# Pacing the Pool engine's row gathers with a scratch memset after each indirect DMA

A Trainium2 kernel in raw Bass, reviewed for correctness before it was run.

## The reference

~~~python
import numpy as np
import jax
import jax.numpy as jnp
def _softmax(x, axis=-1):
    return jax.nn.softmax(x, axis=axis)
def _gelu(x):
    return jax.nn.gelu(x, approximate=True)
def _silu(x):
    return jax.nn.silu(x)
def _sigmoid(x):
    return jax.nn.sigmoid(x)
def _layernorm(x, axis=-1, eps=1e-05):
    m = jnp.mean(x, axis=axis, keepdims=True)
    v = jnp.var(x, axis=axis, keepdims=True)
    return (x - m) / jnp.sqrt(v + eps)
def _scatter_add(tgt, idx, src, axis=0):
    return tgt.at[idx].add(src)
def _segment_sum(src, seg, n):
    return jax.ops.segment_sum(src, seg, n)
kernel_name = 'mk_dlrm_tower_d1_rec_r8_ef8a60'
def setup_inputs(seed: int=0):
    np.random.seed(seed)
    _w = jnp.asarray
    def _rec_inputs():
        import jax
        import jax.numpy as jnp
        _tk = jax.random.key(seed)
        dense_ctx = jax.random.normal(jax.random.fold_in(_tk, 190), (2048, 16), jnp.float32)
        ids = jnp.stack([jax.random.randint(jax.random.fold_in(_tk, 200 + f), (2048,), 0, v, jnp.int32) for f, v in enumerate([125000, 12500, 12500, 1250, 1250, 125000, 12500, 12500, 1000, 125000, 12500, 12500, 1000, 1000, 1250, 12500, 1000, 12500, 1250, 1000, 1000, 1250, 1000, 1250, 1000, 1250, 1000, 1000, 1000, 1250, 1250, 1000])], axis=1)
        tbl_0 = 0.05 * jax.random.normal(jax.random.fold_in(_tk, 500 + 0), (125000, 64), jnp.float32)
        tbl_1 = 0.05 * jax.random.normal(jax.random.fold_in(_tk, 500 + 1), (12500, 64), jnp.float32)
        tbl_2 = 0.05 * jax.random.normal(jax.random.fold_in(_tk, 500 + 2), (12500, 64), jnp.float32)
        tbl_3 = 0.05 * jax.random.normal(jax.random.fold_in(_tk, 500 + 3), (1250, 64), jnp.float32)
        tbl_4 = 0.05 * jax.random.normal(jax.random.fold_in(_tk, 500 + 4), (1250, 64), jnp.float32)
        tbl_5 = 0.05 * jax.random.normal(jax.random.fold_in(_tk, 500 + 5), (125000, 64), jnp.float32)
        tbl_6 = 0.05 * jax.random.normal(jax.random.fold_in(_tk, 500 + 6), (12500, 64), jnp.float32)
        tbl_7 = 0.05 * jax.random.normal(jax.random.fold_in(_tk, 500 + 7), (12500, 64), jnp.float32)
        tbl_8 = 0.05 * jax.random.normal(jax.random.fold_in(_tk, 500 + 8), (1000, 64), jnp.float32)
        tbl_9 = 0.05 * jax.random.normal(jax.random.fold_in(_tk, 500 + 9), (125000, 64), jnp.float32)
        tbl_10 = 0.05 * jax.random.normal(jax.random.fold_in(_tk, 500 + 10), (12500, 64), jnp.float32)
        tbl_11 = 0.05 * jax.random.normal(jax.random.fold_in(_tk, 500 + 11), (12500, 64), jnp.float32)
        tbl_12 = 0.05 * jax.random.normal(jax.random.fold_in(_tk, 500 + 12), (1000, 64), jnp.float32)
        tbl_13 = 0.05 * jax.random.normal(jax.random.fold_in(_tk, 500 + 13), (1000, 64), jnp.float32)
        tbl_14 = 0.05 * jax.random.normal(jax.random.fold_in(_tk, 500 + 14), (1250, 64), jnp.float32)
        tbl_15 = 0.05 * jax.random.normal(jax.random.fold_in(_tk, 500 + 15), (12500, 64), jnp.float32)
        tbl_16 = 0.05 * jax.random.normal(jax.random.fold_in(_tk, 500 + 16), (1000, 64), jnp.float32)
        tbl_17 = 0.05 * jax.random.normal(jax.random.fold_in(_tk, 500 + 17), (12500, 64), jnp.float32)
        tbl_18 = 0.05 * jax.random.normal(jax.random.fold_in(_tk, 500 + 18), (1250, 64), jnp.float32)
        tbl_19 = 0.05 * jax.random.normal(jax.random.fold_in(_tk, 500 + 19), (1000, 64), jnp.float32)
        tbl_20 = 0.05 * jax.random.normal(jax.random.fold_in(_tk, 500 + 20), (1000, 64), jnp.float32)
        tbl_21 = 0.05 * jax.random.normal(jax.random.fold_in(_tk, 500 + 21), (1250, 64), jnp.float32)
        tbl_22 = 0.05 * jax.random.normal(jax.random.fold_in(_tk, 500 + 22), (1000, 64), jnp.float32)
        tbl_23 = 0.05 * jax.random.normal(jax.random.fold_in(_tk, 500 + 23), (1250, 64), jnp.float32)
        tbl_24 = 0.05 * jax.random.normal(jax.random.fold_in(_tk, 500 + 24), (1000, 64), jnp.float32)
        tbl_25 = 0.05 * jax.random.normal(jax.random.fold_in(_tk, 500 + 25), (1250, 64), jnp.float32)
        tbl_26 = 0.05 * jax.random.normal(jax.random.fold_in(_tk, 500 + 26), (1000, 64), jnp.float32)
        tbl_27 = 0.05 * jax.random.normal(jax.random.fold_in(_tk, 500 + 27), (1000, 64), jnp.float32)
        tbl_28 = 0.05 * jax.random.normal(jax.random.fold_in(_tk, 500 + 28), (1000, 64), jnp.float32)
        tbl_29 = 0.05 * jax.random.normal(jax.random.fold_in(_tk, 500 + 29), (1250, 64), jnp.float32)
        tbl_30 = 0.05 * jax.random.normal(jax.random.fold_in(_tk, 500 + 30), (1250, 64), jnp.float32)
        tbl_31 = 0.05 * jax.random.normal(jax.random.fold_in(_tk, 500 + 31), (1000, 64), jnp.float32)
        _rk = jax.random.fold_in(_tk, 7)
        W_top1 = 0.0441942 * jax.random.normal(jax.random.fold_in(_tk, 801), (512, 512), jnp.float32)
        W_top2 = 0.0441942 * jax.random.normal(jax.random.fold_in(_tk, 802), (512, 256), jnp.float32)
        W_top3 = 0.0625 * jax.random.normal(jax.random.fold_in(_tk, 803), (256, 1), jnp.float32)
        b_top1 = jnp.zeros((512,), jnp.float32)
        b_top2 = jnp.zeros((256,), jnp.float32)
        return (dense_ctx, ids, tbl_0, tbl_1, tbl_2, tbl_3, tbl_4, tbl_5, tbl_6, tbl_7, tbl_8, tbl_9, tbl_10, tbl_11, tbl_12, tbl_13, tbl_14, tbl_15, tbl_16, tbl_17, tbl_18, tbl_19, tbl_20, tbl_21, tbl_22, tbl_23, tbl_24, tbl_25, tbl_26, tbl_27, tbl_28, tbl_29, tbl_30, tbl_31, W_top1, b_top1, W_top2, b_top2, W_top3)
    dense_ctx, ids, tbl_0, tbl_1, tbl_2, tbl_3, tbl_4, tbl_5, tbl_6, tbl_7, tbl_8, tbl_9, tbl_10, tbl_11, tbl_12, tbl_13, tbl_14, tbl_15, tbl_16, tbl_17, tbl_18, tbl_19, tbl_20, tbl_21, tbl_22, tbl_23, tbl_24, tbl_25, tbl_26, tbl_27, tbl_28, tbl_29, tbl_30, tbl_31, W_top1, b_top1, W_top2, b_top2, W_top3 = _rec_inputs()
    def _L0_rec_setup():
        import jax, jax.numpy as jnp
        import numpy as np
        B, F, E = (512, 32, 64)
        P = F * (F - 1) // 2
        key = jax.random.key(seed)
        k1, k2 = jax.random.split(key)
        x = jax.random.normal(k1, (B, F, E), dtype=jnp.float32)
        kernel = jax.random.normal(k2, (E, P, E), dtype=jnp.float32) * 0.05
        return {'x': x, 'kernel': kernel}
    _L0_rec_all = _L0_rec_setup()
    _L0_rec_in = {k: v for k, v in _L0_rec_all.items() if k in ('kernel',)}
    del _L0_rec_all
    return {'dense_ctx': dense_ctx, 'ids': ids, 'tbl_0': tbl_0, 'tbl_1': tbl_1, 'tbl_2': tbl_2, 'tbl_3': tbl_3, 'tbl_4': tbl_4, 'tbl_5': tbl_5, 'tbl_6': tbl_6, 'tbl_7': tbl_7, 'tbl_8': tbl_8, 'tbl_9': tbl_9, 'tbl_10': tbl_10, 'tbl_11': tbl_11, 'tbl_12': tbl_12, 'tbl_13': tbl_13, 'tbl_14': tbl_14, 'tbl_15': tbl_15, 'tbl_16': tbl_16, 'tbl_17': tbl_17, 'tbl_18': tbl_18, 'tbl_19': tbl_19, 'tbl_20': tbl_20, 'tbl_21': tbl_21, 'tbl_22': tbl_22, 'tbl_23': tbl_23, 'tbl_24': tbl_24, 'tbl_25': tbl_25, 'tbl_26': tbl_26, 'tbl_27': tbl_27, 'tbl_28': tbl_28, 'tbl_29': tbl_29, 'tbl_30': tbl_30, 'tbl_31': tbl_31, 'W_top1': W_top1, 'b_top1': b_top1, 'W_top2': W_top2, 'b_top2': b_top2, 'W_top3': W_top3, 'L0_rec_kernel': _L0_rec_in['kernel']}
def reference(dense_ctx, ids, tbl_0, tbl_1, tbl_2, tbl_3, tbl_4, tbl_5, tbl_6, tbl_7, tbl_8, tbl_9, tbl_10, tbl_11, tbl_12, tbl_13, tbl_14, tbl_15, tbl_16, tbl_17, tbl_18, tbl_19, tbl_20, tbl_21, tbl_22, tbl_23, tbl_24, tbl_25, tbl_26, tbl_27, tbl_28, tbl_29, tbl_30, tbl_31, W_top1, b_top1, W_top2, b_top2, W_top3, L0_rec_kernel):
    import jax
    import jax.numpy as jnp
    def _L0_rec_ref(x, kernel):
        import jax, jax.numpy as jnp
        import numpy as np
        B, F, E = (512, 32, 64)
        P = F * (F - 1) // 2
        nf = x.shape[1]
        row_idx, col_idx = np.triu_indices(nf, k=1)
        p = x[:, row_idx, :]
        q = x[:, col_idx, :]
        kp = jnp.einsum('bpe,fpe,bpf->bp', p, kernel, q)
        return kp
    e = jnp.stack([tbl_0[ids[:, 0]], tbl_1[ids[:, 1]], tbl_2[ids[:, 2]], tbl_3[ids[:, 3]], tbl_4[ids[:, 4]], tbl_5[ids[:, 5]], tbl_6[ids[:, 6]], tbl_7[ids[:, 7]], tbl_8[ids[:, 8]], tbl_9[ids[:, 9]], tbl_10[ids[:, 10]], tbl_11[ids[:, 11]], tbl_12[ids[:, 12]], tbl_13[ids[:, 13]], tbl_14[ids[:, 14]], tbl_15[ids[:, 15]], tbl_16[ids[:, 16]], tbl_17[ids[:, 17]], tbl_18[ids[:, 18]], tbl_19[ids[:, 19]], tbl_20[ids[:, 20]], tbl_21[ids[:, 21]], tbl_22[ids[:, 22]], tbl_23[ids[:, 23]], tbl_24[ids[:, 24]], tbl_25[ids[:, 25]], tbl_26[ids[:, 26]], tbl_27[ids[:, 27]], tbl_28[ids[:, 28]], tbl_29[ids[:, 29]], tbl_30[ids[:, 30]], tbl_31[ids[:, 31]]], axis=1)
    z = _L0_rec_ref(e, L0_rec_kernel)
    z = z.reshape(z.shape[0], -1)
    h = jnp.concatenate([z, dense_ctx], axis=1)
    h = jnp.maximum(h @ W_top1 + b_top1, 0.0)
    h = jnp.maximum(h @ W_top2 + b_top2, 0.0)
    y = h @ W_top3
    return y
_drawn_inputs = setup_inputs
def setup_inputs(seed=0):
    import zlib
    import numpy as np
    out = dict(_drawn_inputs(seed))
    spreads = {'b_top1': (0.0, 0.1), 'b_top2': (0.0, 0.1)}
    factors = {'tbl_0': 6.413,
     'tbl_1': 5.931,
     'tbl_2': 5.79,
     'tbl_3': 5.841,
     'tbl_4': 4.74,
     'tbl_5': 6.029,
     'tbl_6': 5.631,
     'tbl_7': 5.011,
     'tbl_8': 5.646,
     'tbl_9': 5.807,
     'tbl_10': 5.564,
     'tbl_11': 5.427,
     'tbl_12': 5.258,
     'tbl_13': 5.173,
     'tbl_14': 5.735,
     'tbl_15': 5.652,
     'tbl_16': 5.334,
     'tbl_17': 5.952,
     'tbl_18': 5.013,
     'tbl_19': 5.405,
     'tbl_20': 5.226,
     'tbl_21': 5.622,
     'tbl_22': 5.976,
     'tbl_23': 5.897,
     'tbl_24': 5.938,
     'tbl_25': 5.478,
     'tbl_26': 5.614,
     'tbl_27': 5.534,
     'tbl_28': 5.855,
     'tbl_29': 5.589,
     'tbl_30': 5.66,
     'tbl_31': 6.04}
    for name, (base, spread) in spreads.items():
        noise = np.random.default_rng([zlib.crc32(name.encode()), seed]).standard_normal(out[name].shape)
        drawn = base * np.exp(spread * noise) if base else spread * noise
        out[name] = jnp.asarray(drawn.astype(out[name].dtype))
    for name, factor in factors.items():
        out[name] = (out[name] * factor).astype(out[name].dtype)
    return out
~~~

## The kernel before

This version passed the check below.

~~~python
import itertools
from contextlib import ExitStack
import concourse.bass as bass
from concourse import mybir
F32 = mybir.dt.float32
I32 = mybir.dt.int32
ALU = mybir.AluOpType
ACT = mybir.ActivationFunctionType
B, F, E = 2048, 32, 64
DENSE, H1, H2 = 16, 512, 256
P = 128
N = 512
TILES = N // P
CHUNKS = B // N
SEGMENTS = ((0, 0, 2), (0, 2, 4), (1, 0, 4), (2, 0, 4), (3, 0, 4))
PAIRS = F // 2
KEPT = 4
ROW_RING = 4
XT_RING = 22
Y_RING = 3
PRODUCT_RING = 4
BATCH_RING = 4
Z_RING = 4
SPECIALS = PAIRS // 4
BATCH_Q = tuple(range(KEPT, PAIRS))
MIXED = 4
SPECIAL_BEHIND = {5: 0, 8: 1, 12: 2}
GRAIN = 4
DVE_SHARE = (8, 6, 6, 6, 6)
BURSTS = (
    "050201 300000 120400 310000 210300 420200 500100 220500 400100 300203 400100 400200 460501 300200",
    "420300 320200 420200 400100 420300 600000 300400 420100 320100 300100 500000 323610T 424300 412300",
    "412200 511000 400100 310010 412300 411300 402400 411100 411400 411300 401401 401200 400200 401300",
    "420100 421300 420100 400200 420100 401500 411301 401301T 411400 412100 412400 402300 411400 400110",
    "411400 410010 411201 401500 402320 410010 423300 402000 411300 411300 401400T 411300 401200 412300",
    "411300 411430 402300 401410 413300 401300 401400 411100 402400 400000 502000 300000T",
)
def chunk(g):
    return SEGMENTS[g][0]
def tiles(g):
    return range(SEGMENTS[g][1], SEGMENTS[g][2])
def half(g):
    return len(tiles(g)) < TILES
def columns(g):
    return slice(SEGMENTS[g][1] * P, SEGMENTS[g][2] * P)
def first_of(c):
    return min(g for g in range(len(SEGMENTS)) if chunk(g) == c)
def last_of(c):
    return max(g for g in range(len(SEGMENTS)) if chunk(g) == c)
def stored_duos():
    duos = []
    for q in range(1, PAIRS):
        duos += [("block", s, q) for s in range(q)]
        if q % 4 == 3:
            duos.append(("special", q // 4, None))
    return duos
def duo_order():
    duos = []
    for q in range(1, PAIRS):
        own = [("block", s, q) for s in range(q) if s >= KEPT or q not in BATCH_Q]
        if 1 < q < KEPT:
            own[0:2] = own[1], own[0]
        if q in SPECIAL_BEHIND:
            own.append(("special", SPECIAL_BEHIND[q], None))
        elif q == PAIRS - 1:
            own.insert(4, ("special", SPECIALS - 1, None))
        duos += own
    return duos
STORED = stored_duos()
PLACE = {duo: d for d, duo in enumerate(STORED)}
DUO = duo_order()
DUOS = len(DUO)
QUADS = DUOS // 2
Z_QUADS = P // 8
Z_BANKS = -(-QUADS // Z_QUADS)
LAST_ROWS = 2 * (QUADS - (Z_BANKS - 1) * Z_QUADS)
PIECES = [(0, 4)] + [(d, d + 8) for d in range(4, len(STORED), 8)]
LAYERS = ([(1, n, kb) for n in range(4) for kb in range(4)] + [(2, n, kb) for n in range(2) for kb in range(4)]
          + [(3, 0, kb) for kb in range(2)])
GROUPS = 7
BANK_ENDS = [min(QUADS, Z_QUADS * (kb + 1)) - 1 for kb in range(Z_BANKS)]
def top_pair(duo):
    return duo[2] if duo[0] == "block" else 4 * duo[1] + 3
def units_of(g, quad):
    pair = (2 * quad, 2 * quad + 1)
    if half(g) and all(DUO[a][0] == "block" for a in pair):
        return [("quad", g, quad)]
    return [("duo", g, a) for a in pair]
def unit_duos(unit):
    return (unit[2],) if unit[0] == "duo" else (2 * unit[2], 2 * unit[2] + 1)
def burst_order(bursts):
    units = [unit for g in range(len(SEGMENTS)) for quad in range(QUADS) for unit in units_of(g, quad)]
    pairs = [(g, q) for g in range(len(SEGMENTS)) for q in range(PAIRS)]
    steps, layers, batches, quads, towers = [], [], [], [], 0
    def take(queue, count):
        assert count <= len(queue)
        taken = queue[:count]
        del queue[:count]
        return taken
    def turn(count):
        turned = take(pairs, count)
        batches.extend([("batch", g, q, t) for g, q in turned if q in BATCH_Q for t in tiles(g)])
        while turned:
            g, q = turned[0]
            together = 2 if turned[1:2] == [(g, q + 1)] and (chunk(g) * PAIRS + q + 1) % XT_RING else 1
            steps.append(("turn", g, tuple(q for _, q in take(turned, together))))
    for burst in bursts:
        duos, turns, before, fill, behind, late = map(int, burst[:6])
        for unit in take(units, duos):
            steps.append(unit)
            if unit[0] == "quad" or unit[2] % 2:
                quads.append((unit[1], unit_duos(unit)[-1] // 2))
        steps += take(layers, before)
        turn(turns)
        if burst[6:]:
            steps.append(("turn_batch", towers))
            towers += 1
        steps += take(batches, fill)
        steps += take(layers, behind)
        turn(late)
        for g, quad in take(quads, len(quads)):
            if quad == (Z_BANKS - 1) * Z_QUADS:
                steps.append(("mix", g))
            steps.append(("sum", g, quad))
            if quad == QUADS - 1 and g == last_of(chunk(g)) and chunk(g) < CHUNKS - 1:
                layers += [("layer", chunk(g)) + piece for piece in LAYERS]
    assert not (units or pairs or batches or layers or quads) and towers == CHUNKS
    return steps
ORDER = burst_order(" ".join(BURSTS).split())
UNIT = [step for step in ORDER if step[0] in ("duo", "quad", "batch", "turn", "turn_batch")]
UNIT_OF = {step: g for g, step in enumerate(UNIT)}
TURN_OF = {(unit[1], q): g for g, unit in enumerate(UNIT) if unit[0] == "turn" for q in unit[2]}
DUO_UNIT = {(unit[1], a): unit for unit in UNIT if unit[0] in ("duo", "quad") for a in unit_duos(unit)}
PRODUCT = [unit for unit in UNIT if unit[0] in ("duo", "quad")]
PRODUCT_OF = {unit: n for n, unit in enumerate(PRODUCT)}
SUM_OF = {step[1:]: n for n, step in enumerate(step for step in ORDER if step[0] == "sum")}
BATCH = [unit for unit in UNIT if unit[0] == "batch"]
BATCH_OF = {unit: n for n, unit in enumerate(BATCH)}
DVE_SUMS = {unit for n, unit in enumerate(BATCH) if n % DVE_SHARE[unit[1]] == 1}
VECTOR_SUMS = list(itertools.accumulate(unit in DVE_SUMS for unit in BATCH))
def field_pair(duo, bank, half):
    kind, s, q = duo
    if kind == "block":
        return 2 * q + bank, 2 * s + half
    a, b, c, d = range(4 * s, 4 * s + 4)
    if bank:
        return (2 * b + 1, 2 * b) if half else (2 * a + 1, 2 * a)
    return (2 * c, 2 * c + 1) if half else (2 * d, 2 * d + 1)
def z_rows():
    def batch_pairs(q):
        return [(i, 2 * q + bank) for bank in range(2) for i in range(2 * KEPT)]
    rows = []
    for kb in range(Z_BANKS):
        for r in range(P):
            column_tile, s, half = r // 32, r % 32 // 2, r % 2
            quad = kb * Z_QUADS + s
            if quad < QUADS:
                duo = DUO[2 * quad + column_tile // 2]
                rows.append(tuple(sorted(field_pair(duo, column_tile % 2, half))))
            else:
                mixed = batch_pairs(BATCH_Q[column_tile]) + [4 * column_tile + i for i in range(4)]
                rows.append(mixed[r % 32 - LAST_ROWS])
    for q in BATCH_Q[MIXED:]:
        rows += batch_pairs(q)
    return rows
def dlrm_tower(nc, ids, tables, pair_kernel, dense, w1, b1, w2, b2, w3, out):
    with ExitStack() as ctx:
        def psum(name, shape):
            return ctx.enter_context(nc.psum_tensor(name, shape, F32))
        def sem(name):
            return ctx.enter_context(nc.semaphore(name))
        def sb(name, shape, dt=F32):
            return ctx.enter_context(nc.sbuf_tensor(name, shape, dt))
        kernel_sb = sb("kernel_sb", [P, len(STORED), 2 * E])
        xt = sb("xt", [P, XT_RING, N])
        special = sb("special", [P, 2, N])
        kept_rows = sb("kept_rows", [P, 2, TILES, 2 * KEPT, E])
        rows = sb("rows", [P, ROW_RING, TILES, 2, E])
        products = sb("products", [P, PRODUCT_RING, 2, N])
        batch_products = sb("batch_products", [P, BATCH_RING, 2, 2 * KEPT, E])
        z_batch = sb("z_batch", [P, TILES, 2, P])
        z_turned = sb("z_turned", [P, N])
        z_sb = sb("z_sb", [P, Z_RING, N])
        w1_sb = sb("w1_sb", [P, 4, H1])
        w2_sb = sb("w2_sb", [P, 4, H2])
        w3_sb = sb("w3_sb", [P, 2, 32])
        b1_sb = sb("b1_sb", [P, 4])
        b2_sb = sb("b2_sb", [P, 2])
        h1_sb = sb("h1_sb", [P, 4, N])
        h2_sb = sb("h2_sb", [P, 2, N])
        idx = sb("idx", [P, B // P, F], I32)
        identity = sb("identity", [P, P])
        selector = sb("selector", [P, 62])
        y_ps = [psum(f"y_ps{i}", [P, 2, N]) for i in range(Y_RING)]
        sum_ps = psum("sum_ps", [P, N])
        layer_ps = psum("layer_ps", [P, N])
        ids_landed = [sem(f"ids_landed{i}") for i in range(2)]
        kept_landed = [[sem(f"kept_landed{lane}_{q}") for q in range(KEPT)] for lane in range(2)]
        rows_landed = [[sem(f"rows_landed{lane}_{i}") for i in range(ROW_RING)] for lane in range(2)]
        identity_cleared = sem("identity_cleared")
        identity_made = sem("identity_made")
        selector_cleared = sem("selector_cleared")
        selector_made = sem("selector_made")
        z_cleared = sem("z_cleared")
        kernel_landed = [sem(f"kernel_landed{i}") for i in range(len(PIECES))]
        weights_landed = sem("weights_landed")
        dense_landed = sem("dense_landed")
        special_landed = sem("special_landed")
        unit_ready = sem("unit_ready")
        unit_done = sem("unit_done")
        quad_summed = sem("quad_summed")
        batch_summed = {"vector": sem("batch_summed_dve"), "scalar": sem("batch_summed_act")}
        mixed = sem("mixed")
        bank_kept = sem("bank_kept")
        layer_ready = sem("layer_ready")
        layer_kept = sem("layer_kept")
        out_written = sem("out_written")
        def slot_of(g, q):
            return (chunk(g) * PAIRS + q) % XT_RING
        def x_of(g, q):
            return xt[:, slot_of(g, q), columns(g)]
        def rows_of(g, q, t):
            if q < KEPT:
                return kept_rows[:, chunk(g) % 2, t, 2 * q:2 * q + 2]
            return rows[:, (q - KEPT) % ROW_RING, t]
        def lane(g):
            return int(SEGMENTS[g][1] > 0)
        def landed(g, q):
            return kept_landed[lane(g)][q] if q < KEPT else rows_landed[lane(g)][(q - KEPT) % ROW_RING]
        def landings(g, q):
            uses, own = (1, 1) if q < KEPT else ((PAIRS - KEPT) // ROW_RING, (q - KEPT) // ROW_RING + 1)
            before = sum(len(tiles(i)) for i in range(g) if lane(i) == lane(g))
            return 2 * 16 * (uses * before + own * len(tiles(g)))
        def z_of(c, kb):
            return z_sb[:, (c * Z_BANKS + kb) % Z_RING] if kb < Z_BANKS else z_turned[:]
        def batch_sums(unit):
            n = BATCH_Q.index(unit[2])
            if n < MIXED:
                return z_batch[:, unit[3], 0, 32 * n + LAST_ROWS:32 * n + LAST_ROWS + 16]
            return z_batch[:, unit[3], 1, 16 * (n - MIXED):16 * (n - MIXED) + 16]
        def half_place(a):
            return int(DUO[a][1] > DUO[a ^ 1][1])
        def product_of(g, a):
            unit = DUO_UNIT[g, a]
            first = half_place(a) * (N // 2) if unit[0] == "quad" else 0
            return PRODUCT_OF[unit] % PRODUCT_RING, slice(first, first + len(tiles(g)) * P)
        def batch_owner(unit):
            return "vector" if unit in DVE_SUMS else "scalar"
        def batches_summed(owner, upto):
            by_vector = VECTOR_SUMS[upto]
            return by_vector if owner == "vector" else upto + 1 - by_vector
        def last_batch(g, blocks):
            return max(n for n, unit in enumerate(BATCH) if unit[1] == g and unit[2] in blocks)
        def tower_bank(c, layer, n):
            if c < CHUNKS - 1 or layer == 3:
                return layer_ps[:]
            return y_ps[n // 2][:, n % 2] if layer == 1 else y_ps[2][:, n]
        def out_row(c):
            return 32 * (c % 4)
        def group(c, layer, n):
            return c * GROUPS + {1: n, 2: 4 + n, 3: 6}[layer]
        block = ctx.enter_context(nc.Block())
        @block.gpsimd
        def _(pool):
            nc.gpsimd.memset(identity[:], 0.0).then_inc(identity_cleared, 1)
            pool.wait_ge(identity_cleared, 1)
            nc.gpsimd.affine_select(out=identity[:], in_=identity[:], compare_op=ALU.not_equal, fill=1.0, base=0,
                                    pattern=[[-1, P]], channel_multiplier=1).then_inc(identity_made, 1)
            for g in range(len(SEGMENTS)):
                c, before = chunk(g), first_of(chunk(g)) - 1
                if g == 0:
                    pool.wait_ge(ids_landed[0], 16)
                elif g == first_of(1):
                    pool.wait_ge(ids_landed[1], 16)
                for q in range(PAIRS):
                    if q < KEPT and c >= 2:
                        pool.wait_ge(unit_done, max(UNIT_OF[unit] for unit in BATCH if chunk(unit[1]) == c - 2) + 1)
                    elif q >= KEPT + ROW_RING:
                        pool.wait_ge(unit_ready, TURN_OF[g, q - ROW_RING] + 1)
                    elif q >= KEPT and c:
                        pool.wait_ge(unit_ready, TURN_OF[before, q - ROW_RING + PAIRS - KEPT] + 1)
                    for h in range(2):
                        j = 2 * q + h
                        for t in tiles(g):
                            n = c * TILES + t
                            pool.indirect_dma_start(rows_of(g, q, t)[:, h, :], None, tables[j],
                                                    bass.IndirectOffsetOnAxis(ap=idx[:, n, j:j + 1], axis=0)
                                                    ).then_inc(landed(g, q), 16)
        @block.sync
        def _(sp):
            sp.dma_start(idx[:, 0:TILES], ids[:, 0:TILES]).then_inc(ids_landed[0], 16)
            for p, (lo, hi) in enumerate(PIECES):
                sp.dma_start(kernel_sb[:, lo:hi, :], pair_kernel[:, lo:hi, :]).then_inc(kernel_landed[p], 16)
                if p == 3:
                    sp.dma_start(idx[:, TILES:], ids[:, TILES:]).then_inc(ids_landed[1], 16)
            for dst, src in ((w1_sb, w1), (w2_sb, w2), (w3_sb, w3), (b1_sb, b1), (b2_sb, b2)):
                sp.dma_start(dst[:], src).then_inc(weights_landed, 16)
            def place_dense(c):
                first = c * TILES
                for m in range(4):
                    sp.dma_start(z_batch[:, :, 0, 32 * m + 32 - 4:32 * m + 32],
                                 dense[:, first:first + TILES, 4 * m:4 * m + 4]).then_inc(dense_landed, 16)
            def place_special(g, u):
                n = g * SPECIALS + u
                if n:
                    before = DUO_UNIT[(n - 1) // SPECIALS, DUO.index(("special", (n - 1) % SPECIALS, None))]
                    sp.wait_ge(unit_done, UNIT_OF[before] + 1)
                sp.wait_ge(unit_done, TURN_OF[g, 4 * u + 3] + 1)
                low, high, cols = slice(0, E), slice(E, P), columns(g)
                sp.dma_start(special[low, 1, cols], x_of(g, 4 * u)[low, :]).then_inc(special_landed, 16)
                sp.dma_start(special[high, 1, cols], x_of(g, 4 * u + 1)[low, :]).then_inc(special_landed, 16)
                sp.dma_start(special[high, 0, cols], x_of(g, 4 * u + 2)[high, :]).then_inc(special_landed, 16)
                sp.dma_start(special[low, 0, cols], x_of(g, 4 * u + 3)[high, :]).then_inc(special_landed, 16)
            def write_out(c):
                sp.wait_ge(layer_kept, group(c, 3, 0) + 1)
                row = out_row(c)
                sp.dma_start(out[:, c * N:c * N + N], z_turned[row:row + 1, :]).then_inc(out_written, 16)
            sp.wait_ge(z_cleared, 1)
            place_dense(0)
            for step in ORDER:
                if step[0] == "turn":
                    for q in step[2]:
                        if q % 4 == 3:
                            place_special(step[1], q // 4)
                elif step[0] == "mix" and step[1] == last_of(chunk(step[1])) and chunk(step[1]) < CHUNKS - 1:
                    sp.wait_ge(mixed, step[1] + 1)
                    place_dense(chunk(step[1]) + 1)
                elif step == ("layer", step[1]) + LAYERS[-1]:
                    write_out(step[1])
            write_out(CHUNKS - 1)
            sp.wait_ge(out_written, CHUNKS * 16)
        @block.tensor
        def _(pe):
            low, high = slice(0, E), slice(E, P)
            def turn_half(into, rows_of_tile, part):
                return nc.tensor.transpose(into, rows_of_tile[part, :], identity[part, part])
            def turn(y, g, pairs):
                for n, q in enumerate(pairs):
                    pe.wait_ge(landed(g, q), landings(g, q))
                    for m, t in enumerate(tiles(g)):
                        x, place = rows_of(g, q, t).rearrange("p h e -> p (h e)"), (n * len(tiles(g)) + m) * E
                        turn_half(y[:, 0, place:place + E], x, low)
                        last = turn_half(y[:, 1, place:place + E], x, high)
                last.then_inc(unit_ready, 1)
            def wait_for_batches(g, blocks):
                upto = last_batch(g, blocks)
                pe.wait_ge(batch_summed["scalar"], batches_summed("scalar", upto))
                if batches_summed("vector", upto):
                    pe.wait_ge(batch_summed["vector"], batches_summed("vector", upto))
            def turn_batch(y, c):
                for g in range(first_of(c), last_of(c) + 1):
                    wait_for_batches(g, BATCH_Q)
                for t in range(TILES):
                    turn_half(y[:, 0, t * E:t * E + E], z_batch[:, t, 1, :], low)
                    last = turn_half(y[:, 1, t * E:t * E + E], z_batch[:, t, 1, :], high)
                last.then_inc(unit_ready, 1)
            def mix(g):
                pe.wait_ge(bank_kept, (g + 1) * Z_BANKS - 1)
                wait_for_batches(g, BATCH_Q[:MIXED])
                pe.wait_ge(dense_landed, (chunk(g) + 1) * 4 * 16)
                pe.wait_ge(z_cleared, 1)
                for t in tiles(g):
                    last = nc.tensor.matmul(sum_ps[:, t * P:(t + 1) * P], z_batch[:, t, 0, :], identity[:],
                                            start=(t == tiles(g)[0]), stop=False)
                last.then_inc(mixed, 1)
            def duo(y, g, a):
                kind, s, q = DUO[a]
                d, y = PLACE[DUO[a]], y[:, :, 0:len(tiles(g)) * P]
                if kind == "block":
                    nc.tensor.matmul(y[:, 0, :], kernel_sb[low, d, :], x_of(g, q)[low, :], start=True, stop=True)
                    last = nc.tensor.matmul(y[:, 1, :], kernel_sb[high, d, :], x_of(g, q)[high, :], start=True, stop=True)
                else:
                    nc.tensor.matmul(y[low, 0, :], kernel_sb[low, d, low], x_of(g, 4 * s + 3)[low, :], start=True, stop=True)
                    nc.tensor.matmul(y[low, 1, :], kernel_sb[high, d, low], x_of(g, 4 * s)[high, :], start=True, stop=True)
                    nc.tensor.matmul(y[high, 0, :], kernel_sb[low, d, high], x_of(g, 4 * s + 2)[low, :],
                                     start=True, stop=True)
                    last = nc.tensor.matmul(y[high, 1, :], kernel_sb[high, d, high], x_of(g, 4 * s + 1)[high, :],
                                            start=True, stop=True)
                last.then_inc(unit_ready, 1)
            def quad(y, g, number):
                for a in (2 * number, 2 * number + 1):
                    d, q, place = PLACE[DUO[a]], DUO[a][2], slice(half_place(a) * (N // 2), half_place(a) * (N // 2) + N // 2)
                    nc.tensor.matmul(y[:, 0, place], kernel_sb[low, d, :], x_of(g, q)[low, :], start=True, stop=True)
                    last = nc.tensor.matmul(y[:, 1, place], kernel_sb[high, d, :], x_of(g, q)[high, :], start=True, stop=True)
                last.then_inc(unit_ready, 1)
            def batch(y, g, q, t):
                d, samples = PLACE["block", 0, q], slice(t * P, t * P + P)
                x = xt[:, slot_of(g, q), samples]
                nc.tensor.matmul(y[:, 0, :], x[low, :],
                                 kernel_sb[low, d:d + KEPT, :].rearrange("p d f -> p (d f)"), start=True, stop=True)
                nc.tensor.matmul(y[:, 1, :], x[high, :],
                                 kernel_sb[high, d:d + KEPT, :].rearrange("p d f -> p (d f)"),
                                 start=True, stop=True).then_inc(unit_ready, 1)
            def add_up(g, quad):
                pe.wait_ge(unit_done, UNIT_OF[DUO_UNIT[g, 2 * quad + 1]] + 1)
                kb, s = quad // Z_QUADS, quad % Z_QUADS
                if s == 0 and g * Z_BANKS + kb >= 1:
                    pe.wait_ge(bank_kept, g * Z_BANKS + kb)
                last_bank = kb == Z_BANKS - 1
                for m in range(4):
                    slot, place = product_of(g, 2 * quad + m // 2)
                    last = nc.tensor.matmul(sum_ps[32 * m:32 * m + 32, columns(g)], selector[:, 30 - 2 * s:62 - 2 * s],
                                            products[:, slot, m % 2, place],
                                            start=(s == 0 and not last_bank), stop=(quad in BANK_ENDS))
                last.then_inc(quad_summed, 1)
            def layer(c, l, n, kb):
                if kb == 0 and group(c, l, n):
                    pe.wait_ge(layer_kept, group(c, l, n))
                if l == 1:
                    if n == 0 and kb == 0 and c == 0:
                        pe.wait_ge(weights_landed, 5 * 16)
                    if n == 0 and kb < Z_BANKS:
                        pe.wait_ge(bank_kept, last_of(c) * Z_BANKS + kb + 1)
                    elif n == 0:
                        pe.wait_ge(unit_done, UNIT_OF["turn_batch", c] + 1)
                    last = nc.tensor.matmul(layer_ps[:], w1_sb[:, kb, n * P:n * P + P], z_of(c, kb),
                                            start=(kb == 0), stop=(kb == 3))
                elif l == 2:
                    last = nc.tensor.matmul(layer_ps[:], w2_sb[:, kb, n * P:n * P + P], h1_sb[:, kb],
                                            start=(kb == 0), stop=(kb == 3))
                else:
                    last = nc.tensor.matmul(layer_ps[out_row(c):out_row(c) + 32], w3_sb[:, kb, :], h2_sb[:, kb],
                                            start=(kb == 0), stop=(kb == 1))
                if kb == 3 or l == 3 and kb == 1:
                    last.then_inc(layer_ready, 1)
            def last_tower(c):
                pe.wait_ge(unit_done, len(UNIT))
                pe.wait_ge(bank_kept, (last_of(c) + 1) * Z_BANKS - 1)
                early = [kb for kb in range(4) if kb != Z_BANKS - 1]
                for n in range(4):
                    for kb in early:
                        nc.tensor.matmul(tower_bank(c, 1, n), w1_sb[:, kb, n * P:n * P + P], z_of(c, kb),
                                         start=(kb == 0), stop=False)
                pe.wait_ge(bank_kept, (last_of(c) + 1) * Z_BANKS)
                for n in range(4):
                    nc.tensor.matmul(tower_bank(c, 1, n), w1_sb[:, Z_BANKS - 1, n * P:n * P + P], z_of(c, Z_BANKS - 1),
                                     start=False, stop=True).then_inc(layer_ready, 1)
                for kb in range(4):
                    pe.wait_ge(layer_kept, group(c, 1, kb) + 1)
                    for n in range(2):
                        last = nc.tensor.matmul(tower_bank(c, 2, n), w2_sb[:, kb, n * P:n * P + P], h1_sb[:, kb],
                                                start=(kb == 0), stop=(kb == 3))
                        if kb == 3:
                            last.then_inc(layer_ready, 1)
                for kb in range(2):
                    pe.wait_ge(layer_kept, group(c, 2, kb) + 1)
                    last = nc.tensor.matmul(layer_ps[out_row(c):out_row(c) + 32], w3_sb[:, kb, :], h2_sb[:, kb],
                                            start=(kb == 0), stop=(kb == 1))
                last.then_inc(layer_ready, 1)
            pe.wait_ge(identity_made, 1)
            pe.wait_ge(selector_made, 2)
            turned, pieces, g = 0, 0, 0
            for step in ORDER:
                kind = step[0]
                if kind == "sum":
                    add_up(step[1], step[2])
                    continue
                if kind == "mix":
                    mix(step[1])
                    continue
                if kind == "layer":
                    layer(*step[1:])
                    continue
                y = y_ps[g % Y_RING]
                if g >= Y_RING:
                    pe.wait_ge(unit_done, g - Y_RING + 1)
                if kind in ("duo", "quad", "batch"):
                    duos = [] if kind == "batch" else [DUO[a] for a in unit_duos(step)]
                    pairs = [step[2]] if kind == "batch" else [top_pair(of) for of in duos]
                    needed = max(TURN_OF[step[1], q] for q in pairs) + 1
                    if needed > turned:
                        turned = needed
                        pe.wait_ge(unit_done, turned)
                    place = max([PLACE[of] for of in duos] or [PLACE["block", KEPT - 1, step[2]]])
                    while pieces < len(PIECES) and PIECES[pieces][0] <= place:
                        pe.wait_ge(kernel_landed[pieces], 16)
                        pieces += 1
                if kind == "duo":
                    duo(y, *step[1:])
                elif kind == "quad":
                    quad(y, *step[1:])
                elif kind == "batch":
                    batch(y, *step[1:])
                elif kind == "turn":
                    turn(y, *step[1:])
                else:
                    turn_batch(y, step[1])
                g += 1
            last_tower(CHUNKS - 1)
        @block.scalar
        def _(act):
            def copy(dst, src):
                return nc.scalar.activation(dst, src, ACT.Copy)
            def copy_bank(g, kb):
                act.wait_ge(quad_summed, SUM_OF[g, BANK_ENDS[kb]] + 1)
                c = chunk(g)
                if c and kb == 1:
                    act.wait_ge(layer_ready, group(c - 1, 1, 3) + 1)
                copy(z_of(c, kb)[:, columns(g)], sum_ps[:, columns(g)]).then_inc(bank_kept, 1)
            def keep_layer(c, l, n):
                act.wait_ge(layer_ready, group(c, l, n) + 1)
                bank = tower_bank(c, l, n)
                if l == 1:
                    nc.scalar.activation(h1_sb[:, n], bank, ACT.Relu, bias=b1_sb[:, n:n + 1]).then_inc(layer_kept, 1)
                elif l == 2:
                    nc.scalar.activation(h2_sb[:, n], bank, ACT.Relu, bias=b2_sb[:, n:n + 1]).then_inc(layer_kept, 1)
                else:
                    row = out_row(c)
                    copy(z_turned[row:row + 32], bank[row:row + 32, :]).then_inc(layer_kept, 1)
            def sum_pair(unit, column):
                n = BATCH_OF[unit]
                if column == 0:
                    act.wait_ge(unit_done, UNIT_OF[unit] + 1)
                    if chunk(unit[1]) and unit[2:] == (BATCH_Q[0], 0):
                        act.wait_ge(mixed, unit[1])
                    if chunk(unit[1]) and unit[2:] == (BATCH_Q[MIXED], 0):
                        act.wait_ge(unit_ready, UNIT_OF["turn_batch", chunk(unit[1]) - 1] + 1)
                product = batch_products[:, n % BATCH_RING, column // 8, column % 8, :]
                last = nc.scalar.activation(product, product, ACT.Copy, accum_out=batch_sums(unit)[:, column:column + 1])
                if column == 15:
                    last.then_inc(batch_summed["scalar"], 1)
            act.wait_ge(weights_landed, 5 * 16)
            open_sums, g = [], 0
            for step in ORDER:
                kind = step[0]
                if kind == "sum" and step[2] in BANK_ENDS:
                    copy_bank(step[1], step[2] // Z_QUADS)
                elif kind == "layer" and (step[4] == 3 or step[2:] == LAYERS[-1]):
                    keep_layer(*step[1:4])
                if kind == "batch" and BATCH_OF[step] >= BATCH_RING:
                    due = [pair for pair in open_sums if BATCH_OF[pair[0]] <= BATCH_OF[step] - BATCH_RING]
                    for unit, column in due:
                        sum_pair(unit, column)
                    del open_sums[:len(due)]
                if kind == "batch" and step not in DVE_SUMS:
                    open_sums += [(step, column) for column in range(16)]
                ready = [pair for pair in open_sums if UNIT_OF[pair[0]] + 2 <= g][:GRAIN]
                for unit, column in ready:
                    sum_pair(unit, column)
                del open_sums[:len(ready)]
                if kind in ("duo", "quad", "batch", "turn", "turn_batch"):
                    g += 1
            for n in range(4):
                keep_layer(CHUNKS - 1, 1, n)
            for n in range(2):
                keep_layer(CHUNKS - 1, 2, n)
            keep_layer(CHUNKS - 1, 3, 0)
        @block.vector
        def _(dve):
            nc.vector.memset(selector[:], 0.0).then_inc(selector_cleared, 1)
            dve.wait_ge(selector_cleared, 1)
            nc.vector.memset(selector[0:E, 30:31], 1.0).then_inc(selector_made, 1)
            nc.vector.memset(selector[E:P, 31:32], 1.0).then_inc(selector_made, 1)
            nc.vector.memset(z_batch[:, :, 0, :], 0.0).then_inc(z_cleared, 1)
            def by_halves(columns_of_tiles):
                return columns_of_tiles.rearrange("p (t b n) -> p b t n", b=2, n=E)
            def sum_batch(unit):
                dve.wait_ge(unit_done, UNIT_OF[unit] + 1)
                if chunk(unit[1]) and unit[2] < BATCH_Q[MIXED]:
                    dve.wait_ge(mixed, unit[1])
                nc.vector.tensor_reduce(batch_sums(unit),
                                        batch_products[:, BATCH_OF[unit] % BATCH_RING].rearrange("p b i e -> p (b i) e"),
                                        mybir.AxisListType.X, ALU.add).then_inc(batch_summed["vector"], 1)
            open_sums = []
            for step in ORDER:
                kind = step[0]
                if kind == "sum":
                    for unit in open_sums:
                        sum_batch(unit)
                    open_sums = []
                if kind in ("sum", "mix", "layer"):
                    continue
                g = UNIT_OF[step]
                y = y_ps[g % Y_RING]
                dve.wait_ge(unit_ready, g + 1)
                if kind in ("duo", "quad"):
                    n, duos = PRODUCT_OF[step], unit_duos(step)
                    if n >= PRODUCT_RING:
                        old = PRODUCT[n - PRODUCT_RING]
                        dve.wait_ge(quad_summed, SUM_OF[old[1], unit_duos(old)[0] // 2] + 1)
                    of, s, _ = DUO[duos[0]]
                    into, cols = products[:, n % PRODUCT_RING], columns(step[1])
                    size = len(tiles(step[1])) * P
                    if kind == "quad":
                        lower, upper = sorted(slot_of(step[1], DUO[a][1]) for a in duos)
                        by = xt[:, lower:upper + 1:upper - lower, cols].unsqueeze(1).to_broadcast([P, 2, 2, size])
                        nc.vector.tensor_tensor(into.rearrange("p b (d n) -> p b d n", d=2),
                                                y[:].rearrange("p b (d n) -> p b d n", d=2), by, ALU.mult).then_inc(unit_done, 1)
                    else:
                        if of == "block":
                            by = x_of(step[1], s).unsqueeze(1).to_broadcast([P, 2, size])
                        else:
                            dve.wait_ge(special_landed, 4 * 16 * (step[1] * SPECIALS + s + 1))
                            by = special[:, :, cols]
                        nc.vector.tensor_tensor(into[:, :, 0:size], y[:, :, 0:size], by, ALU.mult).then_inc(unit_done, 1)
                elif kind == "batch":
                    c, t = chunk(step[1]), step[3]
                    n = BATCH_OF[step]
                    if n >= BATCH_RING:
                        if BATCH[n - BATCH_RING] in open_sums:
                            sum_batch(open_sums.pop(0))
                        owner = batch_owner(BATCH[n - BATCH_RING])
                        dve.wait_ge(batch_summed[owner], batches_summed(owner, n - BATCH_RING))
                    by = kept_rows[:, c % 2, t].rearrange("p i e -> p (i e)").unsqueeze(1).to_broadcast([P, 2, N])
                    into = batch_products[:, n % BATCH_RING].rearrange("p b i e -> p b (i e)")
                    nc.vector.tensor_tensor(into, y[:], by, ALU.mult).then_inc(unit_done, 1)
                    if step in DVE_SUMS:
                        open_sums.append(step)
                elif kind == "turn":
                    pairs, size = step[2], len(tiles(step[1])) * P
                    slot = slot_of(step[1], pairs[0])
                    into = xt[:, slot:slot + len(pairs), columns(step[1])]
                    if len(pairs) == 1:
                        into, turned = by_halves(into[:, 0]), y[:, :, 0:size // 2].rearrange("p b (t n) -> p b t n", n=E)
                    else:
                        into = into.rearrange("p s (t b n) -> p b s t n", b=2, n=E)
                        turned = y[:, :, 0:size].rearrange("p b (s t n) -> p b s t n", s=2, n=E)
                    nc.vector.tensor_copy(into, turned).then_inc(unit_done, 1)
                else:
                    if step[1]:
                        dve.wait_ge(out_written, step[1] * 16)
                    nc.vector.tensor_copy(by_halves(z_turned[:]), y[:, :, 0:N // 2].rearrange("p b (t n) -> p b t n", n=E)
                                          ).then_inc(unit_done, 1)
def kernel(**inputs):
    import numpy as np
    import concourse.bacc as bacc
    from concourse.bass_utils import run_bass_kernel_spmd
    pair_number = {}
    for i in range(F):
        for j in range(i + 1, F):
            pair_number[i, j] = len(pair_number)
    ids = np.ascontiguousarray(np.asarray(inputs["ids"]).reshape(B // P, P, F).transpose(1, 0, 2))
    by_pair = np.asarray(inputs["L0_rec_kernel"]).transpose(1, 0, 2)
    pair_kernel = np.empty((2, E, len(STORED), 2, E), np.float32)
    for d, duo in enumerate(STORED):
        for bank in range(2):
            for half in range(2):
                moving, by = field_pair(duo, bank, half)
                own = by_pair[pair_number[by, moving]] if by < moving else by_pair[pair_number[moving, by]].T
                pair_kernel[bank, :, d, half, :] = own
    pair_kernel = pair_kernel.reshape(P, len(STORED), 2 * E)
    pairs = len(pair_number)
    w1_rows = [pair_number[r] if isinstance(r, tuple) else pairs + r for r in z_rows()]
    w1 = np.ascontiguousarray(np.asarray(inputs["W_top1"])[w1_rows].reshape(4, P, H1).transpose(1, 0, 2))
    w2 = np.ascontiguousarray(np.asarray(inputs["W_top2"]).reshape(4, P, H2).transpose(1, 0, 2))
    w3 = np.ascontiguousarray(np.broadcast_to(np.asarray(inputs["W_top3"]).reshape(2, P).T[:, :, None], (P, 2, 32)))
    b1 = np.ascontiguousarray(np.asarray(inputs["b_top1"]).reshape(4, P).T)
    b2 = np.ascontiguousarray(np.asarray(inputs["b_top2"]).reshape(2, P).T)
    dense = np.ascontiguousarray(np.asarray(inputs["dense_ctx"]).reshape(B // P, P, DENSE).transpose(1, 0, 2))
    arrays = {"ids": ids, "pair_kernel": pair_kernel, "dense": dense, "w1": w1, "b1": b1, "w2": w2, "b2": b2, "w3": w3}
    for f in range(F):
        arrays[f"tbl_{f}"] = np.ascontiguousarray(inputs[f"tbl_{f}"])
    nc = bacc.Bacc("TRN2", target_bir_lowering=False, num_devices=1)
    ap = {n: nc.dram_tensor(n + "_dram", a.shape, mybir.dt.from_np(a.dtype), kind="ExternalInput").ap()
          for n, a in arrays.items()}
    out = nc.dram_tensor("out_dram", (1, B), F32, kind="ExternalOutput").ap()
    dlrm_tower(nc, ap["ids"], [ap[f"tbl_{f}"] for f in range(F)], ap["pair_kernel"], ap["dense"], ap["w1"], ap["b1"],
               ap["w2"], ap["b2"], ap["w3"], out)
    r = run_bass_kernel_spmd(nc, [{n + "_dram": a for n, a in arrays.items()}], core_ids=[0])
    return r.results[0]["out_dram"].reshape(B, 1)
~~~

## The change

The change spaces out the indirect gathers that the Pool engine issues. After each `indirect_dma_start` the Pool engine fills a small scratch tile, `pause`, of `PAUSE = 200` fp32 columns, so that the next gather is issued a little later. The scratch tile has no consumer, and its completions are counted on a semaphore of their own, `paused`. The gathers, their order, their semaphores and all arithmetic stay as they were.

~~~diff
--- before.py
+++ after.py
@@ -25,8 +25,9 @@
 BATCH_Q = tuple(range(KEPT, PAIRS))
 MIXED = 4
 SPECIAL_BEHIND = {5: 0, 8: 1, 12: 2}
 GRAIN = 4
+PAUSE = 200
 DVE_SHARE = (8, 6, 6, 6, 6)
 BURSTS = (
     "050201 300000 120400 310000 210300 420200 500100 220500 400100 300203 400100 400200 460501 300200",
     "420300 320200 420200 400100 420300 600000 300400 420100 320100 300100 500000 323610T 424300 412300",
@@ -190,8 +191,9 @@
         h2_sb = sb("h2_sb", [P, 2, N])
         idx = sb("idx", [P, B // P, F], I32)
         identity = sb("identity", [P, P])
         selector = sb("selector", [P, 62])
+        pause = sb("pause", [P, PAUSE])
         y_ps = [psum(f"y_ps{i}", [P, 2, N]) for i in range(Y_RING)]
         sum_ps = psum("sum_ps", [P, N])
         layer_ps = psum("layer_ps", [P, N])
         ids_landed = [sem(f"ids_landed{i}") for i in range(2)]
@@ -201,8 +203,9 @@
         identity_made = sem("identity_made")
         selector_cleared = sem("selector_cleared")
         selector_made = sem("selector_made")
         z_cleared = sem("z_cleared")
+        paused = sem("paused")
         kernel_landed = [sem(f"kernel_landed{i}") for i in range(len(PIECES))]
         weights_landed = sem("weights_landed")
         dense_landed = sem("dense_landed")
         special_landed = sem("special_landed")
@@ -285,8 +288,9 @@
                             n = c * TILES + t
                             pool.indirect_dma_start(rows_of(g, q, t)[:, h, :], None, tables[j],
                                                     bass.IndirectOffsetOnAxis(ap=idx[:, n, j:j + 1], axis=0)
                                                     ).then_inc(landed(g, q), 16)
+                            nc.gpsimd.memset(pause[:], 0.0).then_inc(paused, 1)
         @block.sync
         def _(sp):
             sp.dma_start(idx[:, 0:TILES], ids[:, 0:TILES]).then_inc(ids_landed[0], 16)
             for p, (lo, hi) in enumerate(PIECES):
~~~

## The check

The check is the build for the chip, then a run in the instruction-level simulator with its race detector on. The run must end, and the outputs must be finite and agree with the reference within bounds. The ways it can end:

A. it passes
B. a data race: two accesses to the same memory (SBUF, PSUM or DRAM) that nothing orders, a PSUM bank conflict among them
C. a semaphore race: a wait that different increments can meet, or an increment or clear that is not ordered with a wait and can change what the wait sees
D. deadlock or hang: instructions wait on each other for ever, whether the build finds the cycle, the simulator stops, or the run times out
E. NaN or inf turns up in an output or on the way
F. wrong values: finite, but they differ from the reference by more than the check allows
G. a read of memory that was never written or still holds another tile's data, or an access out of bounds
H. the build refuses the kernel: no space, an operand or instruction that the hardware rules do not allow, or a check of the builder such as low-precision accumulation
I. the chip stops the program with an error

## The review, before the run

**What is new.** There is one SBUF tile, one semaphore and one instruction in the innermost gather loop: `nc.gpsimd.memset(pause[:], 0.0).then_inc(paused, 1)`. Everything else is unchanged from a version that passed.

**Ordering on `pause`.** The only writer is the Pool engine, and there is no reader. The loop visits 2+2+4+4+4 = 16 tiles with 32 fields each, so 512 memsets write the same 800 bytes in all 128 partitions. No `wait_ge(paused, ...)` exists anywhere, so program order is the only thing between memset i and memset i+1.

The existing Pool waits do not help. For segment 0, q = 0..7 needs only `ids_landed[0]`. That gives 8·2·2 = 32 memsets in a row without any further wait. Apart from one on `ids_landed[1]`, later waits are on `unit_ready` and `unit_done`. Those cover PE and DVE progress, which depends on gather completions and not on a memset finishing. A gather issued after a memset shows that the memset was dispatched, not that it completed.

On the chip each Q7 core serves its own 16 partitions in order. The Trainium skill's GPSIMD Engine Reference says that a core starts its next instruction when its own share is done, and that completion gates only what waits on the semaphore. Equal zeros over the same partitions are therefore harmless to values. A race detector that requires a semaphore between overlapping accesses still sees 511 unordered write-after-write pairs.

The old code treats this case as needing a wait. `nc.vector.memset(selector[:], 0.0).then_inc(selector_cleared, 1)` is followed by `dve.wait_ge(selector_cleared, 1)` before the same engine overwrites parts of two columns. `identity_cleared` does the same on Pool ahead of `affine_select`. The DVE also waits on its own `batch_summed["vector"]` before it reuses a `batch_products` slot. No non-PE pair in the old code relies on bare program order for overlapping bytes. Even the `z_batch` memset precedes later reductions through `unit_done`, which later DVE instructions raise.

**SBUF space.** The old tiles sum to 211,984 bytes per partition, with `kernel_sb` 63,488 and `xt` 45,056 the largest. Adding 800 gives 212,784. The usable size is about 208 KiB, which leaves almost nothing. Padding to 32 bytes still fits, while 128-byte padding would not. This is tight but probably accepted.

**Semaphores.** The count is about 53 of 256. `paused` ends at 512, and `special_landed` already reaches 1,280, so the magnitude is not new. With no wait on it, no wait can be met by the wrong increment.

**Gathers.** `landed(g, q)` still receives +16 per gather and `landings` is unchanged. Ring guards such as `pool.wait_ge(unit_ready, TURN_OF[g, q - ROW_RING] + 1)` still precede the overwrites of `rows`. Slower issue cannot break them.

**Deadlock.** A memset waits on nothing, so it only delays gathers. PE waits for `landings` and Pool waits for earlier turns, so the wait graph is the same. The 512 short memsets add modest run time.

**Hardware rules.** `pause` is SBUF fp32 over 128 partitions, and memset on Pool is already used for `identity`. PSUM is untouched.

**Numerics and uninitialised reads.** `pause` is never read and overlaps no live tensor, so outputs are unchanged. NaN and wrong values are closed.

**Least trusted place.** It is the repeated unguarded write to the single `pause` tile. The remaining doubt is whether the detector accepts write-after-write in program order on one engine. The explicit `selector_cleared` wait suggests that it does not.

Chances: A 30%, B 60%, C 1%, D 2%, E 0.5%, F 0.5%, G 0.5%, H 5%, I 0.5%.

Forecast: B

## The result

The version failed with a data race.

~~~text
RaceCondition: Single-core race (core 0)
WRITE(pause) without proper synchronization with prior op WRITE(pause) which is Pool instruction #9, but this WRITE is only synchronized with Pool instructions through #5.
Prior Instruction I-61 :  PL Memset out=[dt.float32@pause_set:[[200, 128], [1, 200]]] mode=Const constant=0  update:S[paused]++1
Current Instruction I-65 :  PL Memset out=[dt.float32@pause_set:[[200, 128], [1, 200]]] mode=Const constant=0  update:S[paused]++1
~~~

## The repair

A later version passed the same check. Against the failing version:

~~~diff
--- before.py
+++ after.py
@@ -269,6 +269,7 @@
             pool.wait_ge(identity_cleared, 1)
             nc.gpsimd.affine_select(out=identity[:], in_=identity[:], compare_op=ALU.not_equal, fill=1.0, base=0,
                                     pattern=[[-1, P]], channel_multiplier=1).then_inc(identity_made, 1)
+            pauses = 0
             for g in range(len(SEGMENTS)):
                 c, before = chunk(g), first_of(chunk(g)) - 1
                 if g == 0:
@@ -289,7 +290,10 @@
                             pool.indirect_dma_start(rows_of(g, q, t)[:, h, :], None, tables[j],
                                                     bass.IndirectOffsetOnAxis(ap=idx[:, n, j:j + 1], axis=0)
                                                     ).then_inc(landed(g, q), 16)
+                            if pauses:
+                                pool.wait_ge(paused, pauses)
                             nc.gpsimd.memset(pause[:], 0.0).then_inc(paused, 1)
+                            pauses += 1
         @block.sync
         def _(sp):
             sp.dma_start(idx[:, 0:TILES], ids[:, 0:TILES]).then_inc(ids_landed[0], 16)
~~~

## Which parts matter

Each of these was run through the same check:

- only the part of the repair at lines 272 to 272 (from `for g in range(len(SEGMENTS)):`) of the failing version: failed with a data race, as before

## Why

**The fault.** The inner gather loop now ends with `nc.gpsimd.memset(pause[:], 0.0).then_inc(paused, 1)`. Every trip writes the same scratch tile over its full extent, 128 partitions of 200 fp32 elements. Each memset increments `paused`, but no instruction in the failing version waits on `paused`. Two successive memsets with no other wait between them therefore have only their place in the Pool program to order them.

The race detector did not accept Pool program order as an ordering of these two writes. By its message, it asks how far the later write is synchronized with earlier Pool instructions. The message says that the current write is "only synchronized with Pool instructions through #5", while the earlier overlapping write is "Pool instruction #9". Both instructions are printed as `PL Memset` on `pause_set` with the same access pattern `[[200, 128], [1, 200]]` and the same `update:S[paused]++1`, so the conflict is this new statement against itself.

**Why the existing waits do not help.** In segment 0, the Pool engine waits for `ids_landed[0]` once. It does not reach the `q >= KEPT + ROW_RING` branch until q = 8. With two tiles and two fields per pair, the trips q = 0 to 7 issue 8·2·2 = 32 memsets with no wait between them. The gathers in between increment `landed(g, q)`, which only the tensor engine waits for. An increment that nobody waits for orders nothing.

**What the repair does.** It adds a counter and a wait:

`if pauses:` / `pool.wait_ge(paused, pauses)` before the memset, and `pauses += 1` after it.

Number the memsets from 0. Memset k is preceded by a wait for `paused` to reach k. Only memsets 0 to k−1 can have incremented by then, each by 1, so the value k means that all of them have completed. The loop makes 16 tiles × 32 fields = 512 memsets, and the last wait is for 511. Memset 0 needs no wait, because nothing wrote `pause` earlier. The wait never asks for more than has been issued, so it cannot hang.

This is a true ordering of the writes. It also keeps a memset after each gather in the Pool program, as the change intended; no run shown measures the delay.

**Which lines count.** The `pauses = 0` line alone was run and failed with the same data race, so it orders nothing by itself. It only gives the counter its start. The wait without that line was not run. As Python it would use `pauses` before any value had been assigned, so it depends on the initialisation. The wait is the line that supplies the order, and `pauses += 1` keeps its target correct. The full repair passed.

**What is not settled.** The run stops at one pair, so it does not show how many of the later pairs the detector would also reject. Some lie behind `unit_ready` or `unit_done` waits. The message does not say which trips the two memsets belong to, and the instruction numbers are not counted out here. Another repair, such as alternating scratch tiles, was not run. The kernel before, which has no such memset, passed.

## On a chip

Probably only the checker objects: each memset writes the same zeros over the same 128 partitions, and nothing in the code reads `pause`. The GPSIMD Engine Reference of the Trainium skill says that each Q7 core serves its own 16 partitions of every instruction and starts the next one after its own share. No run on a chip is shown.

## The review in hindsight

The review chose B and named the pair and the mechanism. The deciding step was "No `wait_ge(paused, ...)` exists anywhere, so program order is the only thing between memset i and memset i+1", backed by the count of 32 memsets without a wait in the first eight pairs of segment 0.

It then judged whether the detector would accept program order by looking at the old code, where `selector_cleared` and `identity_cleared` guard same-engine overwrites with an explicit wait. That comparison pointed the right way on the main doubt from the text alone, though the review took it as a suggestion and kept 30% for a pass. It also treated the SBUF space, semaphore and deadlock questions with numbers or by line, and left the tight SBUF space as "probably accepted".

One statement goes further than the run shows: "511 unordered write-after-write pairs". The run reports a single pair, and some later pairs are separated by waits on `unit_ready` or `unit_done`, whose effect on them no run isolates. The forecast did not depend on that number.

## What to carry to other kernels

When a change adds a repeated write to a scratch tile on an engine other than PE, look for the wait or explicit drain that orders each write after the last one, even if one engine does all the writing and nobody reads the tile. A `then_inc` that no `wait_ge` consumes orders nothing for this race detector. Compare with how the same file guards its other same-engine overwrites. A counter with a `wait_ge` on the number of earlier writes passed here, while the counter's initialisation alone did not.
